# A change to a kernel

A Trainium2 kernel in raw Bass. Each change is traced through the code before it is run; then its result is given, and at the end why.

## The inputs

From the reference program:

~~~python
kernel_name = 'mk_xattn_ffn_d4_seqx_r8_f6d955'
~~~

The reference program's inputs, by name, type and shape:

~~~text
x: float32 [4, 512, 128]
ctx_1024: float32 [4, 32, 128]
mask_Bx1xS2_if1: int32 [4, 1, 32]
mask_BxSxS2_if1: int32 [4, 512, 32]
L0_xattn_Wq: float32 [128, 128]
L0_xattn_Wk: float32 [128, 128]
L0_xattn_Wv: float32 [128, 128]
L0_xattn_Wo: float32 [128, 128]
L0_ffn_gate_w: float32 [128, 8]
L0_ffn_fc_w: float32 [8, 128, 512]
L0_ffn_proj_w: float32 [8, 512, 128]
L1_xattn_Wq: float32 [128, 128]
L1_xattn_bq: float32 [128]
L1_xattn_Wk: float32 [128, 128]
L1_xattn_bk: float32 [128]
L1_xattn_Wv: float32 [128, 128]
L1_xattn_bv: float32 [128]
L1_ffn_Wr: float32 [128, 8]
L1_ffn_br: float32 [8]
L1_ffn_W1: float32 [8, 128, 256]
L1_ffn_b1: float32 [8, 256]
L1_ffn_W2: float32 [8, 256, 128]
L1_ffn_b2: float32 [8, 128]
L2_xattn_Wq: float32 [128, 1024]
L2_xattn_Wkv: float32 [128, 2048]
L2_xattn_Wout: float32 [1024, 128]
L2_xattn_bout: float32 [128]
L2_ffn_w1: float32 [512, 128]
L2_ffn_conv_w: float32 [512, 1, 3]
L2_ffn_conv_b: float32 [512]
L2_ffn_w2: float32 [128, 512]
L3_xattn_Wq: float32 [128, 128]
L3_xattn_bq: float32 [128]
L3_xattn_Wk: float32 [128, 128]
L3_xattn_bk: float32 [128]
L3_xattn_Wv: float32 [128, 128]
L3_xattn_bv: float32 [128]
L3_xattn_Wo: float32 [128, 128]
L3_xattn_bo: float32 [128]
L3_ffn_w_gate: float32 [128, 8]
L3_ffn_w_gate_up: float32 [8, 128, 1024]
L3_ffn_w_down: float32 [8, 512, 128]
~~~

## The kernel

This version passes the check below. Parts that the changes do not touch are left out, as marked.

~~~python
from contextlib import ExitStack
import concourse.bass as bass
from concourse import mybir
F32 = mybir.dt.float32
F32R = mybir.dt.float32r
BF16 = mybir.dt.bfloat16
I32 = mybir.dt.int32
ACT = mybir.ActivationFunctionType
ALU = mybir.AluOpType
AX = mybir.AxisListType
P = 128
B, S, D = 4, 512, 128
# ... lines 13 to 19 left out
GT = TILES // GROUPS
GB = B // GROUPS
E, TOPK = 8, 2
# ... lines 23 to 38 left out
MOVES = TOPK * GT
# ... lines 40 to 52 left out
PIECES = 8
PT_TILES = TILES // PIECES
# ... lines 55 to 66 left out
def build(nc, p0, p1, p3, cols, rows, bias, x, mask0, mask3, fc0, pj0, fc1, pj1, fc3, pj3,
          wkv, wq2, wout2, w1t, w2t, cw, out):
    ctx = ExitStack()
    with ctx:
        def sb(name, shape, dt):
            return ctx.enter_context(nc.sbuf_tensor(name, shape, dt))
        def sem(name):
            return ctx.enter_context(nc.semaphore(name))
# ... lines 75 to 83 left out
        bank = [ctx.enter_context(nc.psum_tensor(f"bank{i}", [P, 512], F32)) for i in range(8)]
        ident = sb("ident", [P, P], F32)
        ones_row = sb("ones_row", [1, P], F32)
        ones_bf = sb("ones_bf", [P, P], BF16)
# ... lines 88 to 239 left out
        sum16 = sb("sum16", [P, HL], F32)
        amax = sb("amax", [P, TILES], F32)
        qscale = sb("qscale", [P, TILES], F32)
        qinv = sb("qinv", [P, TILES], F32)
        zmax = sb("zmax", [P, 2], F32)
        zscale = sb("zscale", [P, 2], F32)
        zinv = sb("zinv", [P, TILES], F32)
        in_w0, in_mask0 = (
            sem(n) for n in ("in_w0", "in_mask0"))
        in_x = [sem(f"in_x{g}") for g in range(GROUPS)]
        in_experts = [sem(f"in_experts{i}") for i in range(len(MOE))]
        const_ready, pool_chain, dve_chain = (
            sem(n) for n in ("const_ready", "pool_chain", "dve_chain"))
        xn_ready = sem("xn_ready")
        setup_mm, setup_evac, m_evac, ctx4_ready, mrow_ready = (
            sem(n) for n in ("setup_mm", "setup_evac", "m_evac", "ctx4_ready", "mrow_ready"))
        xt_mm, xt_ready = (
            sem(n) for n in ("xt_mm", "xt_ready"))
        s_mm, s_sub, s_exp, pt_mm, pt_ready = (
            sem(n) for n in ("s_mm", "s_sub", "s_exp", "pt_mm", "pt_ready"))
        o_mm, o_norm, ot_mm, ot_ready, wo_mm, x_added = (
            sem(n) for n in ("o_mm", "o_norm", "ot_mm", "ot_ready", "wo_mm", "x_added"))
        lg_mm, both_ready, rank_mm, routed, dl_ready, ex_ready = (
            sem(n) for n in ("lg_mm", "both_ready", "rank_mm", "routed", "dl_ready", "ex_ready"))
        scattered = [sem(f"scattered{i}") for i in range(3)]
        table_ready, table_mm = (sem(n) for n in ("table_ready", "table_mm"))
        x_loaded = [sem(f"x_loaded{i}") for i in range(RING)]
        ex_t, ex_xc, ex_w, ex_up, ex_act, ex_dn, ex_y = (
            sem(n) for n in ("ex_t", "ex_xc", "ex_w", "ex_up", "ex_act", "ex_dn", "ex_y"))
        stored = sem("stored")
        in_w1, in_w3, in_col, in_row, in_bias, in_rows, in_mask3, in_l2, in_ff2 = (
            sem(n) for n in ("in_w1", "in_w3", "in_col", "in_row", "in_bias", "in_rows", "in_mask3", "in_l2", "in_ff2"))
        s1_mm, s1_evac, s2_mm, s2_evac, s2_act, r_mm, r_evac = (
            sem(n) for n in ("s1_mm", "s1_evac", "s2_mm", "s2_evac", "s2_act", "r_mm", "r_evac"))
        a1_s, a1_sub, a1_exp, a1_p, a1_pt, a1_ptc, a1_o, a1_added = (
            sem(n) for n in ("a1_s", "a1_sub", "a1_exp", "a1_p", "a1_pt", "a1_ptc", "a1_o", "a1_added"))
        x2_n, x2_t, x2_xl, x2_q, x2_m, x2_e, x2_o, x2_ot, x2_otc, x2_y, x2_yc, x2_mm, x2_added = (
            sem(n) for n in ("x2_n", "x2_t", "x2_xl", "x2_q", "x2_m", "x2_e", "x2_o", "x2_ot", "x2_otc", "x2_y", "x2_yc",
                             "x2_mm", "x2_added"))
        fs_sum, fs_mm, fs_ready = (sem(n) for n in ("fs_sum", "fs_mm", "fs_ready"))
        f2_xq, f2_xt, f2_xh, f2_xl, f2_h, f2_z, f2_zq, f2_qt, f2_qtc, f2_dn, f2_added = (
            sem(n) for n in ("f2_xq", "f2_xt", "f2_xh", "f2_xl", "f2_h", "f2_z", "f2_zq", "f2_qt", "f2_qtc",
                             "f2_dn", "f2_added"))
        ex_mul = sem("ex_mul")
        experts_known = sem("experts_known")
        bias_split, bias_out, rows_out, in_key_rows, sel_ready, fs_read, r_read = (
            sem(n) for n in ("bias_split", "bias_out", "rows_out", "in_key_rows", "sel_ready", "fs_read", "r_read"))
        pads_ready, dest_ready, half_done = (sem(n) for n in ("pads_ready", "dest_ready", "half_done"))
        pads_out, in_cb = (sem(n) for n in ("pads_out", "in_cb"))
        y_put = [sem(f"y_put{i}") for i in range(YRING)]
        y_loaded = [sem(f"y_loaded{i}") for i in range(PIECES)]
        first_added, out_ready = (sem(n) for n in ("first_added", "out_ready"))
        mfill_clear, bias_clear, cb_clear = (sem(n) for n in ("mfill_clear", "bias_clear", "cb_clear"))
        UP0, DOWN0 = WA[:, 0, :, :], WA[:, 1, :, :]
        UP1, DOWN1 = WC[:, :, 0:384], WC[:, :, 384:640]
        bias1 = UP1[:, :, 256:384].bitcast(BF16)
        GATE3, DOWN3, UP3 = WB[:, 0, :, :], WB[:, 1, :, :], WA[:, 0, :, :]
        mask3_i = WC[0:PARTS + K, :, :].rearrange("p e f -> p (e f)")[:, 0:B * S].bitcast(I32)
        bias2 = bias_rows[:, :].rearrange("i (e f) -> i e f", e=E)
        bias_flat = bias_dram.rearrange("i p c -> i (p c)")
        oT = wkv_s[:, INNER:2 * INNER].rearrange("p (c r) -> p c r", c=IC)
        kq = wkv_s[:, 0:INNER]
        rrow = vsum[0:B, 0:HK]
        rparts = attn2[0:B, 0:PARTS * HK // 2].bitcast(BF16).rearrange("b (i f) -> b i f", i=PARTS)
        zq = w1_s[:, :].bitcast(BF16).rearrange("p (i f) -> p i f", i=2)
        block = ctx.enter_context(nc.Block())
        @block.sync
        def _(sp):
            x_v = x.rearrange("(g t p) d -> g p t d", g=GROUPS, p=P)
            sp.dma_start(X[:, 0:GT, :], x_v[0]).then_inc(in_x[0], 16)
            sp.dma_start(w0[:, :], p0).then_inc(in_w0, 16)
            sp.dma_start(mask0_i[:, :, :], mask0).then_inc(in_mask0, 16)
            sp.dma_start(X[:, GT:TILES, :], x_v[1]).then_inc(in_x[1], 16)
            sp.dma_start(bias_s[:, :], bias).then_inc(in_bias, 16)
            sp.dma_start(col[:, :], cols).then_inc(in_col, 16)
            sp.dma_start(row[:, :], rows).then_inc(in_row, 16)
            sp.dma_start(w1[:, :], p1).then_inc(in_w1, 16)
            sp.dma_start(w3[:, :], p3).then_inc(in_w3, 16)
            def load_up(layer, dst, src):
                for e in range(E):
                    sp.dma_start(dst[:, e, :], src[e]).then_inc(in_experts[layer], 16)
            def load_down(layer, dst, src):
                for e in range(E):
                    sp.dma_start(dst[:, e, :].rearrange("p (c d) -> p c d", d=D),
                                 src[e].rearrange("(c p) d -> p c d", p=P)).then_inc(in_experts[layer], 16)
            sp.wait_ge(pads_ready, 2)
            for i in range((E * TILES + SPARE) // RING):
                e = i * RING // TILES
                sp.dma_start(xw_tiles[i * RING:(i + 1) * RING].rearrange("t p d -> p t d"),
                             pad_rows[:, e * RING:(e + 1) * RING, :]).then_inc(pads_out, 16)
            load_up(0, UP0, fc0)
            load_down(0, DOWN0, pj0)
            sp.wait_ge(pads_out, 16 * ((E * TILES + SPARE) // RING))
            def experts(layer):
                base = layer * SLOTS
                def load(t):
                    _, (at,) = nc.values_load_multi_w_load_instructions(
# ... lines 337 to 339 left out
                def results(g):
                    for s in range(YRING):
                        sp.wait_ge(y_put[s], 16 * (layer * uses(SLOTS, s, YRING) + uses((FIRST_DONE, SLOTS)[g], s, YRING)))
                    for i in range(g * PIECES // GROUPS, (g + 1) * PIECES // GROUPS):
                        piece = slice(i * PT_TILES, (i + 1) * PT_TILES)
                        sp.dma_start(YT[:, piece, :], yt_rows[layer][:, piece, :]).then_inc(y_loaded[i], 16)
                sp.wait_ge(experts_known, layer + 1)
                if layer:
                    sp.wait_ge(dest_ready, base)
                sp.wait_ge(scattered[0], 16 * MOVES * (layer + 1))
                for t in range(SLOTS):
                    if t == FIRST_ONLY:
                        sp.wait_ge(scattered[1], 16 * (MOVES // 2) * (layer + 1))
                    if t == THREE_ONLY:
                        sp.wait_ge(scattered[2], 16 * (MOVES // 2) * (layer + 1))
                    if t >= RING:
                        sp.wait_ge(dest_ready, base + t - RING + 1)
# ... lines 357 to 360 left out
                    if t == SLOTS - 2:
                        if layer:
                            sp.wait_ge(half_done, GROUPS * layer)
                        results(0)
                if layer == 0:
# ... lines 366 to 368 left out
                    sp.dma_start(Z[:, 0:TAPS, :], cw.unsqueeze(0).broadcast_to([P, TAPS, F2])).then_inc(in_ff2, 16)
# ... lines 370 to 399 left out
            for i in range(PIECES):
# ... lines 401 to 403 left out
            sp.wait_ge(stored, 16 * PIECES)
        @block.gpsimd
        def _(pool):
# ... lines 407 to 412 left out
            pool.tensor_copy(pad_rows[:, :, D + 1], number_i[:, :]).then_inc(pads_ready, 1)
# ... lines 414 to 417 left out
            pool.memset(ones_bf[:, :], 1.0)
# ... lines 419 to 435 left out
            link(pool.affine_select(out=before_bf[:, :], in_=ones_bf[:, :], compare_op=ALU.is_ge, fill=0.0,
                                    base=-1, pattern=[[1, P]], channel_multiplier=-1))
            bm = batch_mask[:, :].rearrange("p (b k) -> p b k", b=B)
            link(pool.affine_select(out=bm, in_=bm, compare_op=ALU.is_ge, fill=0.0,
                                    base=0, pattern=[[-K, B], [0, K]], channel_multiplier=1))
            link(pool.affine_select(out=bm, in_=bm, compare_op=ALU.is_ge, fill=0.0,
                                    base=K - 1, pattern=[[K, B], [0, K]], channel_multiplier=-1))
            link(pool.affine_select(out=late[:, :], in_=late[:, :], compare_op=ALU.is_ge, fill=0.0,
                                    base=-K, pattern=[[0, 1]], channel_multiplier=1))
            pool.iota(expert_i[:, :], [[-1, E]], base=E, channel_multiplier=0)
            pool.iota(token_i[:, :], [[TOPK * P, TILES]], base=0, channel_multiplier=TOPK)
            pool.iota(place_row_i[:, :], [[1, SLOTS]], base=E * TILES - USED, channel_multiplier=0).then_inc(const_ready, 1)
            pool.wait_ge(const_ready, 1)
            pool.tensor_copy(prefer[:, :], expert_i[:, :])
            pool.tensor_copy(ident_bf[:, :], ident[:, :])
            for scan in (cum_a[:, :], cum_b[:, :], ahead_a[:, :, :, :], ahead_b[:, :, :, :]):
                ins = pool.memset(scan, 0.0)
            link(ins)
            pool.sem_inc(const_ready, 1)
            def scatter(layer, group, tile, choice):
                pool.wait_ge(const_ready, 3)
                pool.wait_ge(routed, GROUPS * layer + (2 if group else 1))
                pool.indirect_dma_start(
                    out=xw_dram, out_offset=bass.IndirectOffsetOnAxis(ap=slot_i[:, choice, tile:tile + 1], axis=0),
                    in_=XW[:, tile, :], in_offset=None).then_inc(scattered[group], 16)
            def put(layer, t):
                s = t % YRING
                pool.wait_ge(dest_ready, layer * SLOTS + t + 1)
                pool.wait_ge(ex_y, layer * SLOTS + t + 1)
                if t >= RING:
                    r = (t - RING) % YRING
                    pool.wait_ge(y_put[r], 16 * (layer * uses(SLOTS, r, YRING) + uses(t - RING + 1, r, YRING)))
                if t == 0 and layer:
                    pool.wait_ge(half_done, GROUPS * layer)
                pool.indirect_dma_start(
                    out=yt_dram, out_offset=bass.IndirectOffsetOnAxis(ap=dest_i[:, t:t + 1], axis=0),
                    in_=Y[:, s, :], in_offset=None).then_inc(y_put[s], 16)
            def pause(layer, layers):
                if layer in layers:
                    link(pool.memset(M[:, 1, :], 0.0))
            def experts(layer):
                if layer == 0:
                    pool.wait_ge(pads_out, 16 * ((E * TILES + SPARE) // RING))
                pool.wait_ge(routed, GROUPS * layer + 1)
                for tile in range(GT):
                    scatter(layer, 0, tile, 0)
                if layer == 1:
                    pool.wait_ge(a1_o, B)
                for tile in range(GT):
                    scatter(layer, 0, tile, 1)
                pool.wait_ge(scattered[0], 16 * MOVES * (layer + 1))
                pool.wait_ge(routed, GROUPS * layer + 2)
                for tile in range(GT, GT + GT // 2):
                    for choice in range(TOPK):
                        scatter(layer, 1, tile, choice)
                        pause(layer, (0, 2))
                for t in range(SLOTS):
                    put(layer, t)
                    if t < GT // 2:
                        for choice in range(TOPK):
                            pause(layer, (2,))
                            scatter(layer, 2, GT + GT // 2 + t, choice)
                        pause(layer, (2,))
            pool.memset(UP1[:, :, 256:384], 0.0).then_inc(bias_clear, 1)
            link(pool.memset(score_rows[:, :, :], 0.0))
            pool.affine_select(out=score_rows[:, :, :].rearrange("p b (h k) -> p (b h) k", h=H),
                               in_=score_rows[:, :, :].rearrange("p b (h k) -> p (b h) k", h=H),
                               compare_op=ALU.not_equal, fill=1.0, base=-PARTS, pattern=[[0, B * H], [-1, K]],
                               channel_multiplier=1).then_inc(sel_ready, 1)
            pool.wait_ge(xn_ready, TILES)
            pool.tensor_copy(token_f[:, :], token_i[:, :])
            link(pool.tensor_copy(place_row[:, :], place_row_i[:, :]))
            link(pool.iota(number_i[:, 0:SEGMENTS], [[0, KINDS], [1, E]], base=0, channel_multiplier=0))
            pool.tensor_copy(value[:, 1, :], number_i[:, 0:SEGMENTS])
            link(pool.tensor_copy(expert_no[:, :], number_i[:, 0:SEGMENTS]))
            pool.tensor_scalar(home[:, :], expert_no[:, 0:E], float(TILES * P), None, ALU.mult)
            link(pool.tensor_scalar(tile_home[:, :], expert_no[:, :], float(TILES), -float(E * TILES - USED), ALU.mult, ALU.add))
            link(pool.iota(number_i[:, 0:1], [[0, 1]], base=0, channel_multiplier=1))
            pool.tensor_copy(place_no[:, :], number_i[:, 0:1])
            link(pool.memset(ends[:, 0, :], 0.0))
            pool.sem_inc(const_ready, 1)
            pool.wait_ge(s_mm, TILES)
            pool.memset(bias2[:, :, :].rearrange("p e d -> p (e d)").bitcast(F32), 0.0).then_inc(bias_clear, 1)
            experts(0)
            pool.wait_ge(ex_dn, SLOTS)
            pool.memset(cb[:, :].bitcast(F32), 0.0).then_inc(cb_clear, 1)
            experts(1)
            experts(2)
        @block.scalar
        def _(act):
            def evac_xt(n, batches=range(B)):
                for q in batches:
                    act.wait_ge(xt_mm, turn_of(n, q) + 1)
                    act.activation(XT[:, q * BT:(q + 1) * BT, :], bank[4 + q][:, :].rearrange("p (t c) -> p t c", c=P),
                                   ACT.Copy).then_inc(xt_ready, 1)
            def setup(i):
# ... lines 532 to 704 left out
        def _(dve):
# ... lines 706 to 746 left out
            def mask_row():
                dve.wait_ge(in_mask0, 16)
                dve.wait_ge(mfill_clear, 1)
                dve.tensor_scalar(mrow, mask0_i[:, :, :].unsqueeze(2).broadcast_to([1, B, H, K]),
# ... lines 751 to 759 left out
            def keys(i, b):
                dve.tensor_tensor(kbd[:, b, :, :], kT[:, b, :].unsqueeze(1).broadcast_to([P, H, K]),
                                  head_mask[:, :].unsqueeze(2).broadcast_to([P, H, K]), ALU.mult).then_inc(setup_evac, 1)
# ... lines 763 to 767 left out
            def third_keys(t):
                if t == 1:
                    link(dve.memset(bq_cols[:, :, :], 0.0))
                    link(dve.tensor_copy(bq_cols[:, :, :].rearrange("p a b -> p (a b)")[:, 0::B + 1], bq3.broadcast_to([P, B])))
# ... lines 772 to 774 left out
            def values(i):
                dve.wait_ge(setup_mm, (i + 1) * (B + 2))
                for b in range(B):
                    v = bank[3][:, b * P:(b + 1) * P].rearrange("p (c h d) -> p c h d", c=HC, h=HPC)
                    dve.tensor_tensor(VB[:, b, :, 0:HPC * DK].rearrange("p c (h d) -> p c h d", h=HPC), v,
                                      chunk_mask[:, :].unsqueeze(1).unsqueeze(3).broadcast_to([P, HC, HPC, DK]), ALU.mult)
                    ins = dve.tensor_copy(VB[:, b, :, HPC * DK:VW], chunk_mask[:, :].unsqueeze(1).broadcast_to([P, HC, HPC]))
                ins.then_inc(setup_evac, 1)
            def attention(a):
                for s in range(TILES + 6):
                    if s < TILES:
# ... lines 786 to 788 left out
                        dve.tensor_tensor(PR[:, s % 2, :].rearrange("p (h k) -> p h k", h=H), sc,
                                          smax[:, s % 2, :].unsqueeze(2).broadcast_to([P, H, K]),
# ... lines 791 to 801 left out
                    if 0 <= j < TILES:
# ... lines 803 to 805 left out
                        dve.tensor_tensor(ON[:, j % 2, :].rearrange("p (c h d) -> p c h d", c=HC, h=HPC),
                                          o[:, :, 0:HPC * DK].rearrange("p c (h d) -> p c h d", h=HPC),
                                          rsum[:, j % 2, :].rearrange("p (c h) -> p c h", c=HC).unsqueeze(3)
                                          .broadcast_to([P, HC, HPC, DK]), ALU.mult).then_inc(o_norm, 1)
# ... lines 810 to 818 left out
            def choices(layer, g):
# ... lines 820 to 823 left out
                if layer == 1:
                    link(dve.tensor_tensor(lg[:, :, :], logits, br_all[:, :].unsqueeze(1).broadcast_to(flat), ALU.add))
                else:
                    link(dve.tensor_copy(lg[:, :, :], logits))
                pref = prefer[:, :].unsqueeze(1).broadcast_to(flat)
                def first_of_max(src, mx, onehot):
                    link(dve.tensor_reduce(mx[:, :], src, AX.X, ALU.max))
                    link(dve.tensor_tensor(cand[:, :, :], src, mx[:, :].unsqueeze(2).broadcast_to(flat), ALU.is_equal))
                    link(dve.tensor_tensor(cand[:, :, :], cand[:, :, :], pref, ALU.mult))
                    link(dve.tensor_reduce(c1[:, :], cand[:, :, :], AX.X, ALU.max))
                    link(dve.tensor_tensor(onehot[:, :, :], cand[:, :, :], c1[:, :].unsqueeze(2).broadcast_to(flat),
# ... lines 835 to 848 left out
                dve.tensor_tensor(dl[:, :, :], lg[:, :, :], m1[:, :].unsqueeze(2).broadcast_to(flat), ALU.subtract)
                dve.tensor_tensor(de[:, :], m2[:, :], m1[:, :], ALU.subtract).then_inc(dl_ready, 1)
            def places(layer, g):
# ... lines 852 to 857 left out
                link(dve.tensor_tensor(place[:, :, :], rank, first[:, :].unsqueeze(1).broadcast_to(flat), ALU.add))
# ... lines 859 to 862 left out
                count = bank[2 * g + 1][:, GT * E:(GT + 2) * E].rearrange("p (i e) -> p i e", e=E)
                if g == 0:
                    first_counts(count[:, 1, :])
                else:
                    table(layer, count)
            FLOOR = -0.5 + 0.5 / P
            CEIL = (P - 1) / P - 0.5 + 0.5 / P
            def first_counts(count):
                link(dve.tensor_copy(c8[:, :], count))
# ... lines 872 to 876 left out
            def table(layer, count):
                link(dve.tensor_tensor(c1216[:, :, :], count, c8[:, :].unsqueeze(1).broadcast_to([P, 2, E]), ALU.add))
# ... lines 879 to 898 left out
                link(dve.tensor_tensor(found[rows, :, :], value[rows, :, :],
                                       below[rows, :].unsqueeze(1).broadcast_to([SLOTS, 2, SEGMENTS]), ALU.mult))
                link(dve.tensor_reduce(entry[rows, :], found[rows, :, :], AX.X, ALU.add))
                dve.tensor_tensor(entries[rows, :, :], ident[rows, rows].unsqueeze(1).broadcast_to([SLOTS, 2, SLOTS]),
                                  entry[rows, :].unsqueeze(2).broadcast_to([SLOTS, 2, SLOTS]), ALU.mult).then_inc(table_ready, 1)
# ... lines 904 to 926 left out
            def experts(layer, ups):
                base = layer * SLOTS
                width = ups[0].shape[2]
                def weights(t):
                    _, (e,) = nc.values_load_multi_w_load_instructions(
# ... lines 932 to 937 left out
                def destinations(t):
                    s = t % RING
                    dve.wait_ge(ex_t, base + t + 1)
                    dve.tensor_scalar(dest_i[:, t:t + 1], xrow[s][:, D:D + 1], eid_f[:, t:t + 1], xrow[s][:, D + 1:D + 2],
                                      ALU.is_equal, ALU.add).then_inc(dest_ready, 1)
# ... lines 943 to 952 left out
                for t in range(SLOTS):
# ... lines 954 to 965 left out
                    if t == SLOTS - 3:
                        for i in range(PIECES // GROUPS):
                            add_results(layer, i)
                dve.sem_inc(half_done, 1)
            def third_values(t):
                if t == RING + 1:
# ... lines 972 to 974 left out
                    dve.sem_inc(r_read, 1)
# ... lines 976 to 984 left out
            def convolution(t):
# ... lines 986 to 1006 left out
                if 0 <= j < TAPS:
# ... lines 1008 to 1010 left out
                    if j == TAPS - 1:
                        dve.sem_inc(fs_ready, 1)
            def add_results(layer, i):
                dve.wait_ge(y_loaded[i], 16 * (layer + 1))
# ... lines 1015 to 1019 left out
                if layer == 2:
                    dve.sem_inc(out_ready, 1)
            def combine_second(layer, c):
                for i in range(PIECES // GROUPS, PIECES):
                    dve.wait_ge(y_loaded[i], 16 * (layer + 1))
# ... lines 1025 to 1028 left out
                if c == TOPK - 1:
                    dve.sem_inc(half_done, 1)
            def combine_pieces():
                for i in range(PIECES // GROUPS, PIECES):
                    dve.wait_ge(y_loaded[i], 16 * 3)
# ... lines 1034 to 1041 left out
            def attention1_softmax(g):
# ... lines 1043 to 1048 left out
                link(dve.tensor_tensor(PR[:, 1, columns].rearrange("p (b t k) -> p b t k", b=GB, t=BT),
                                       bank[0][:, columns].rearrange("p (b t k) -> p b t k", b=GB, t=BT),
                                       r1[:, g * GB:(g + 1) * GB, :].unsqueeze(2).broadcast_to([P, GB, BT, K]), ALU.add))
                link(dve.tensor_reduce(top, pr, AX.X, ALU.max))
                dve.tensor_tensor(sc, pr, top.unsqueeze(2).broadcast_to([P, GT, K]), ALU.subtract).then_inc(a1_sub, 1)
# ... lines 1054 to 1056 left out
                dve.tensor_tensor(pr, sc, total.unsqueeze(2).broadcast_to([P, GT, K]), ALU.mult).then_inc(a1_p, 1)
# ... lines 1058 to 1105 left out
            def masked_tokens(batches):
                for b in batches:
                    t = b * BT
                    ins = dve.tensor_tensor(X[:, t + 1:t + BT, :], X[:, t + 1:t + BT, :],
                                            U[:, b, :].unsqueeze(1).broadcast_to([P, BT - 1, D]), ALU.add)
                link(ins)
            def xattn2():
# ... lines 1113 to 1139 left out
                link(dve.tensor_tensor(e16[:, :, :], e16[:, :, :],
                                       sum16[:, :].unsqueeze(1).broadcast_to([P, 2, HL]), ALU.mult))
# ... lines 1142 to 1144 left out
                dve.tensor_tensor(heads(attn2[:, :]), heads(vall[:, :]),
                                  s16[:, :].unsqueeze(2).broadcast_to([P, HL, DL]), ALU.mult)
                link(dve.tensor_tensor(heads(kq), heads(vsum[:, :]),
                                       e16[:, 1, :].unsqueeze(2).broadcast_to([P, HL, DL]), ALU.mult))
# ... lines 1149 to 1222 left out
            dve.memset(pad_rows[:, :, D], -1.0).then_inc(pads_ready, 1)
# ... lines 1224 to 1226 left out
            dve.wait_ge(in_w0, 16)
            dve.wait_ge(const_ready, 1)
            first_keys()
            dve.tensor_copy(ctx4[:, :, :, :], ctxT.rearrange("p (b k) -> p b k", b=B).unsqueeze(2)
                            .broadcast_to([P, B, HPC, K])).then_inc(ctx4_ready, 1)
            dve.wait_ge(in_x[1], 16)
            for t in half(1):
                ins = dve.bn_stats(stats[:, t, :], X[:, t, :])
            link(ins)
            ln_aggregate(everything)
            mask_row()
            ln_rstd(TILES)
            ln_scale(everything, XNR[:, :, :], xn_ready)
            values(0)
            split_biases()
            attention(0)
            dve.wait_ge(const_ready, 3)
            for g in range(GROUPS):
                router(0, g)
            XN0, XN1 = XNR[:, 0:GT, :], XNR[:, GT:TILES, :]
            experts(0, [UP0])
            layer_norm(half(0), XN0, xn_ready)
            attention1_softmax(0)
            attention1_add(0)
            layer_norm(half(0), XN0, xn_ready)
            combine_second(0, 0)
            choices(1, 0)
            combine_second(0, 1)
            places(1, 0)
            layer_norm(half(1), XN1, xn_ready)
            shares(1, 0)
            attention1_softmax(1)
            attention1_add(1)
            layer_norm(half(1), XN1, xn_ready)
            router(1, 1)
            dve.wait_ge(in_rows, 48)
            experts(1, [UP1])
            xattn2()
            ffn2()
            attention(1)
            for g in range(GROUPS):
                router(2, g)
            experts(2, [GATE3, UP3])
# ... lines 1270 to 1275 stand in the diff
                ev = i * (B + 1)
                for b in range(B):
                    pe.wait_ge(setup_evac, ev + b + 1)
                    if b >= 2:
                        pe.wait_ge(m_evac, i * B + b - 1)
                    pe.matmul(bank[1 + i + b % 2][:, :], wq, kbd[:, b, :, :].rearrange("p h k -> p (h k)"),
                              start=True, stop=True).then_inc(setup_mm, 1)
            def values(i, wv):
                pe.wait_ge(ctx4_ready, 1)
                for b in range(B):
                    dst = bank[3][:, b * P:(b + 1) * P]
                    ins = pe.matmul(dst, ctx4[:, b, :, :].rearrange("p h k -> p (h k)"), wv, start=True, stop=(i == 0))
                    if i:
                        ins = pe.matmul(dst, ones_row[:, :], bv3, start=False, stop=True)
                ins.then_inc(setup_mm, 1)
            def key_rows():
                for b in range(B):
                    ins = pe.matmul(bank[2][0:B, :], bq_cols[:, b, :], kbd[:, b, :, :].rearrange("p h k -> p (h k)"),
                                    start=(b == 0), stop=(b == B - 1))
                ins.then_inc(r_mm, 1)
            def setup1():
                pe.wait_ge(s_sub, TILES)
                pe.wait_ge(pt_ready, TILES)
                pe.wait_ge(in_w1, 16)
                pe.wait_ge(in_w3, 16)
                pe.wait_ge(in_col, 16)
                pe.wait_ge(in_row, 16)
                pe.matmul(bank[0][:, P:2 * P], wk3, ctxT, start=True, stop=True).then_inc(setup_mm, 1)
                pe.matmul(bank[0][:, 0:P], wk1, ctxT, start=True, stop=True).then_inc(s1_mm, 1)
                for b in range(B):
                    dst = bank[3][0:K, b * D:(b + 1) * D]
                    pe.matmul(dst, ctxT[:, b * K:(b + 1) * K], wv1, start=True, stop=False)
                    ins = pe.matmul(dst, ones_row[:, 0:K], bv1, start=False, stop=True)
                ins.then_inc(s1_mm, 1)
                pe.wait_ge(s1_evac, 1)
                keys = kT[:, :, :].rearrange("p b k -> p (b k)")
                pe.matmul(bank[1][:, 0:P], wq1, keys, start=True, stop=True).then_inc(s1_mm, 1)
                pe.matmul(bank[2][:, 0:P], bq1.broadcast_to([P, P]), keys, start=True, stop=True)
                pe.matmul(bank[2][:, P:P + E], ones_row[:, :], br1, start=True, stop=True).then_inc(s1_mm, 1)
            def attention1_scores(n, g):
                for j in range(g * GT, (g + 1) * GT):
                    b = j // BT
                    pe.wait_ge(xt_ready, turn_of(n, b) + 1)
# ... lines 1319 to 1329 left out
                    pe.wait_ge(a1_ptc, b + 1)
                    for j in range(BT):
                        ins = pe.matmul(bank[4 + b][:, j * D:(j + 1) * D], PT1[:, b * BT + j, :], V1[:, b, :],
                                        start=True, stop=True)
                    ins.then_inc(a1_o, 1)
            def setup2(r):
                if r == 0:
                    key_rows()
                    values(1, wv3)
                elif r == 1:
                    pe.wait_ge(fs_sum, 1)
                    pe.wait_ge(r_read, 1)
                    pe.matmul(bank[2][:, 0:2], ones_f[:, :], wmean[:, 0, 0:2], start=True, stop=True).then_inc(fs_mm, 1)
                elif r in (2, 3):
                    pe.wait_ge(in_l2, 48)
                    pe.wait_ge(fs_read, 1)
                    pe.wait_ge(setup_evac, 2 * (B + 1))
                    for c in range(2):
                        at = (r - 2) * INNER + c * 512
                        pe.wait_ge(s2_act, 2 * (r - 2))
                        ins = pe.matmul(bank[2 + c][:, :], ctxT, wkv_s[:, at:at + 512], start=True, stop=True)
                    ins.then_inc(s2_mm, 1)
                elif r == 4:
                    pe.wait_ge(s2_act, 4)
                    for c in range(2):
                        ins = pe.matmul(bank[2 + c][:, :], batch_mask[:, :], vall[:, c * 512:(c + 1) * 512], start=True, stop=True)
                    ins.then_inc(s2_mm, 1)
                elif r == 5:
                    pe.wait_ge(s2_act, 6)
                    for c in range(IC):
                        ins = pe.transpose(bank[2 + c // 4][:, c % 4 * P:(c % 4 + 1) * P], vsum[:, c * P:(c + 1) * P], ident[:, :])
                    ins.then_inc(s2_mm, 1)
                elif r == 6:
                    pe.wait_ge(s2_act, 8)
                    for c in range(IC):
                        ins = pe.matmul(bank[2][:, 0:D], attn2[:, c * P:(c + 1) * P], wout_s[:, c, :],
                                        start=(c == 0), stop=(c == IC - 1))
                    ins.then_inc(s2_mm, 1)
                elif r == 7:
                    pe.wait_ge(s2_evac, 1)
                    for b in range(B):
                        dst = bank[3][:, b * D:(b + 1) * D]
                        pe.matmul(dst, ident[:, b * K:b * K + 1].broadcast_to([P, P]), vo[:, :], start=True, stop=False)
                        ins = pe.matmul(dst, ones_row[:, :], bout2, start=False, stop=True)
# ... lines 1374 to 1379 stand in the diff
                ins.then_inc(x2_t, 1)
                pe.wait_ge(x2_xl, 1)
                pe.wait_ge(m_evac, 2 * B)
# ... lines 1383 to 1388 stand in the diff
                for c in range(IC):
                    ins = pe.transpose(bank[2 + c // 4][:, c % 4 * P:(c % 4 + 1) * P], attn2[:, c * P:(c + 1) * P], ident[:, :])
                    if c % 4 == 3:
                        ins.then_inc(x2_ot, 1)
                dst = bank[4][:, 0:B * K]
                for c in range(IC):
                    pe.wait_ge(x2_otc, c // 4 + 1)
                    pe.matmul(dst, wout_s[:, c, :], oT[:, c, :], start=(c == 0), stop=False)
                pe.matmul(dst, bout2, ones_row[:, :], start=False, stop=True).then_inc(x2_y, 1)
                pe.wait_ge(x2_yc, 1)
                pe.wait_ge(s2_evac, 2)
# ... lines 1400 to 1405 stand in the diff
                        pe.wait_ge(f2_xl, b)
                    pe.wait_ge(f2_xq, GB * (BT - 1) + b + 1 if b < GB else TILES)
                    for j in range(BT):
                        ins = pe.transpose(bank[6][:, j * P:(j + 1) * P], XQ[:, b * BT + j, :], ident[:, :])
                    ins.then_inc(f2_xt, 1)
                def up(i):
                    b, at = i // BT, i % BT * P
                    pe.wait_ge(f2_xl, b + 1)
                    if i >= 4:
                        pe.wait_ge(f2_z, i - 3)
                    dst = bank[i % 4][:, :]
                    for j in range(TAPS):
                        for k, (v, w) in enumerate(((xqh, w1c_h), (xqh, w1c_l), (xql, w1c_h))):
                            pe.matmul(dst, v[:, b % 2, at + j:at + j + P], w[:, j, :], start=(j == 0 and k == 0), stop=False)
                    pe.matmul(dst, first_bf[:, :], cb[:, :], start=False, stop=True).then_inc(f2_h, 1)
                def turn(i):
                    pe.wait_ge(f2_zq, i + 1)
                    if i >= 2:
                        pe.wait_ge(f2_qtc, i - 1)
                    zb = bank[4 + i % 2][:, 0:F2 // 2].bitcast(BF16)
                    for c in range(F2C):
                        ins = pe.transpose(zb[:, c * P:(c + 1) * P], zq[:, i % 2, c * P:(c + 1) * P], ident_bf[:, :])
                    ins.then_inc(f2_qt, 1)
                def down(p):
                    if p:
                        pe.wait_ge(f2_added, 2 * p)
                    for i in (2 * p, 2 * p + 1):
                        pe.wait_ge(f2_qtc, i + 1)
                        for c in range(F2C):
                            ins = pe.matmul(bank[7][:, i % 2 * D:(i % 2 + 1) * D], zqT[:, i % 2, c, :], w2q[:, c, :],
                                            start=(c == 0), stop=(c == F2C - 1))
                    ins.then_inc(f2_dn, 1)
                pe.wait_ge(fs_ready, 1)
                pe.wait_ge(in_cb, 16)
                pe.wait_ge(const_ready, 2)
                turn_x(0)
                for p in range(TILES // 2 + 2):
                    if p % 2 == 0 and p // 2 + 1 < B:
                        turn_x(p // 2 + 1)
                    if p < TILES // 2:
                        up(2 * p)
                    if p >= 2:
                        down(p - 2)
                    if p < TILES // 2:
# ... lines 1450 to 1530 left out
            def ranks(layer, g):
                pe.wait_ge(both_ready, layer * GROUPS + g + 1)
                rank = bank[2 * g + 1][:, 0:GT * E]
                count = bank[2 * g + 1][:, GT * E:(GT + 2) * E].rearrange("p (i e) -> p i e", e=E)
                pe.matmul(rank, before_bf[:, :], both[:, g, :, :].rearrange("p t e -> p (t e)"), start=True, stop=False)
                pe.matmul(rank, ones_bf[:, :], ahead_a[:, g, PAD - 1:-1, :].rearrange("p t e -> p (t e)"),
                          start=False, stop=True)
                pe.matmul(count, ones_bf[:, :], ahead_a[:, g, PAD + GT // 2 - 1::GT // 2, :],
# ... lines 1539 to 1544 left out
                for g in range(GROUPS):
                    logits(n, g, gate_w)
                for g in range(GROUPS):
                    ranks(layer, g)
                table(layer)
            def experts(layer, up, dn):
                L = MOE[layer]
                nc_f = L["f"] // P
                base = layer * SLOTS
                done = ex_mul if L["up"] > L["f"] else ex_act
                done_base = 0 if L["up"] > L["f"] else base
                def id_of(t):
                    _, values = nc.values_load_multi_w_load_instructions(
                        eid_i[0:1, bass.ds(t, 1)], engines=[mybir.EngineType.PE], min_val=0, max_val=E - 1,
                        skip_runtime_bounds_check_because="the numbers are clamped where they are made", bass_reorder=False)
                    return values[0]
                def tr_x(t, s4, turn):
                    pe.wait_ge(x_loaded[s4], 16 * (layer * uses(SLOTS, s4)) + 16 * (turn + 1))
                    pe.transpose(bank[4 + s4 % 2][:, 0:P], xrow[s4][:, 0:D], ident[:, :]).then_inc(ex_t, 1)
                def up_mm(t, s4, first=False):
                    pe.wait_ge(ex_xc, t + base + 1)
                    pe.wait_ge(ex_w, t + base + 1)
                    if not first:
                        pe.wait_ge(done, t + (done_base - 1))
                    for k in range(len(up)):
                        for c in range(nc_f):
                            dst = bank[2 * k + s4 % 2][:, c * P:(c + 1) * P]
                            at = k * L["f"] + c * P
                            ins = pe.matmul(dst, wcur[:, s4, at:at + P], xT[s4 % 2][:, :], start=True, stop=not L["bias"])
                            if L["bias"]:
                                ins = pe.matmul(dst, wcur[:, s4, 256:384].bitcast(BF16)[:, c * P:(c + 1) * P],
                                                first_bf[:, :], start=False, stop=True)
                    ins.then_inc(ex_up, 1)
                def dn_mm(t, s4, e, first=False, last=False):
                    if last:
                        pe.wait_ge(done, t + done_base + 1)
                    if not first:
                        pe.wait_ge(ex_y, t + (base - 1))
                    y = bank[6 + s4 % 2][:, 0:D]
                    for c in range(nc_f):
                        ins = pe.matmul(y, hT[s4][:, c, :], dn[:, bass.ds(e, 1), c * P:(c + 1) * P].rearrange("p a d -> p (a d)"),
                                        start=(c == 0), stop=(c == nc_f - 1 and not L["bias"]))
                    if L["bias"]:
                        ins = pe.matmul(y, first_bf[:, :], bias2[:, bass.ds(e, 1), :].rearrange("p a f -> p (a f)"),
# ... lines 1589 to 1594 stand in the diff
                tr_x(2, 2, 0)
                up_mm(1, 1, first=True)
                def round_of(i, steps, first=False):
                    t = RING * i
                    for u in range(steps):
                        e = id_of(t + u)
                        tr_x(t + u + 3, (u + 3) % RING, i + (u + 3) // RING)
                        up_mm(t + u + 2, (u + 2) % RING)
                        dn_mm(t + u, u, e, first=first and u < 2)
                round_of(0, RING, first=layer == 0)
                if layer == 1:
                    for i in range(1, ROUNDS):
                        setup2(i - 1)
                        round_of(i, RING)
                else:
                    with pe.Fori(1, ROUNDS) as i:
                        round_of(i, RING)
                round_of(ROUNDS, STEPS % RING)
                up_mm(SLOTS - 1, (SLOTS - 1) % RING)
                for t in range(STEPS, SLOTS):
                    dn_mm(t, t % RING, id_of(t), last=True)
            pe.wait_ge(const_ready, 1)
            pe.wait_ge(in_w0, 16)
# ... lines 1618 to 1623 stand in the diff
            router(0, 1, gate0)
# ... lines 1625 to 1647 stand in the diff
            attention(1, 4)
            router(2, 5, gate3)
            pe.wait_ge(in_experts[2], 16 * 3 * E)
            experts(2, [GATE3, UP3], DOWN3)
def kernel(**inputs):
    import numpy as _np
    import concourse.bacc as _bacc
    from concourse import mybir as _mybir
    from concourse.bass_utils import run_bass_kernel_spmd as _run
    a = {k: _np.asarray(v) for k, v in inputs.items()}
    ctxT = a["ctx_1024"].reshape(-1, 128).T
    columns = [a[k][:, None] for k in ("L1_xattn_bq", "L1_xattn_bk", "L3_xattn_bq", "L3_xattn_bk")]
    arrays = {
        "p0": _np.concatenate([ctxT, a["L0_xattn_Wk"].T, a["L0_xattn_Wq"], a["L0_xattn_Wv"].T, a["L0_xattn_Wo"].T,
                               a["L0_ffn_gate_w"]], axis=1),
        "p1": _np.concatenate([a["L1_xattn_Wk"].T, a["L1_xattn_Wq"], a["L1_xattn_Wv"].T, a["L1_ffn_Wr"]], axis=1),
        "p3": _np.concatenate([a["L3_xattn_Wk"], a["L3_xattn_Wq"].T, a["L3_xattn_Wv"], a["L3_xattn_Wo"],
                               a["L3_ffn_w_gate"]], axis=1),
        "cols": _np.concatenate(columns, axis=1),
        "rows": _np.concatenate([a["L1_xattn_bv"], a["L3_xattn_bv"], a["L2_xattn_bout"],
                                 a["L1_ffn_br"]])[None],
        "bias": _np.concatenate([a["L1_ffn_b1"].reshape(-1), a["L1_ffn_b2"].reshape(-1),
                                 a["L2_ffn_conv_b"], a["L3_xattn_bo"]]).reshape(128, -1),
        "x": a["x"].reshape(-1, 128),
        "mask0": a["mask_Bx1xS2_if1"].reshape(1, 4, 32),
        "mask3": a["mask_BxSxS2_if1"].reshape(-1, 32).T,
        "fc0": a["L0_ffn_fc_w"],
        "pj0": a["L0_ffn_proj_w"],
        "fc1": a["L1_ffn_W1"],
        "pj1": a["L1_ffn_W2"],
        "fc3": a["L3_ffn_w_gate_up"],
        "pj3": a["L3_ffn_w_down"],
        "wkv": a["L2_xattn_Wkv"],
        "wq2": a["L2_xattn_Wq"],
        "wout2": a["L2_xattn_Wout"],
        "w1t": a["L2_ffn_w1"].T,
        "w2t": a["L2_ffn_w2"].T,
        "cw": a["L2_ffn_conv_w"][:, 0, :].T,
    }
    nc = _bacc.Bacc("TRN2", target_bir_lowering=False, num_devices=1)
    args, maps = [], {}
    for name, v in arrays.items():
        v = _np.ascontiguousarray(v)
        maps[f"in_{name}_dram"] = v
# ... lines 1692 to 1696 left out
~~~

## The check

Each version is built for the chip and then run in the instruction-level simulator with its race detector on. The run must end, and the outputs must be finite and agree with the reference within bounds. A version can fail by a data race, a semaphore race, a deadlock, NaN or inf, wrong values, a read of memory that it has not written, or a refusal by the build. The simulator fills memory that was never written with NaN and refuses most reads of bytes that still belong to an earlier tile.

## Change 1, to the kernel above

~~~diff
--- before.py
+++ after.py
@@ -1270,6 +1270,10 @@
             combine_pieces()
         @block.tensor
         def _(pe):
+            def warm(count, unread):
+                for _ in range(count):
+                    pe.matmul(bank[unread][:, :], ones_bf[:, :], ones_bf[:, :].unsqueeze(1).broadcast_to([P, 4, P]),
+                              start=True, stop=True)
             def keys(wk):
                 pe.matmul(bank[0][:, 0:P], wk, ctxT, start=True, stop=True).then_inc(setup_mm, 1)
             def setup(i, wq):
@@ -1374,6 +1378,8 @@
                     ins.then_inc(s2_mm, 1)
             def xattn2():
                 pe.wait_ge(ex_y, 2 * SLOTS)
+                pe.wait_ge(y_loaded[PIECES - 1], 16 * 2)
+                warm(26, 7)
                 for b in range(B):
                     pe.wait_ge(x2_n, b + 1)
                     ins = pe.transpose(bank[6][:, b * K:(b + 1) * K], XNR[0:K, b, :], ident[0:K, 0:K])
@@ -1383,6 +1389,7 @@
                 for c in range(2):
                     ins = pe.matmul(bank[c][:, :], XL[:, :], wq_s[:, c * 512:(c + 1) * 512], start=True, stop=True)
                 ins.then_inc(x2_q, 1)
+                warm(32, 7)
                 pe.wait_ge(x2_o, 1)
                 pe.wait_ge(setup_evac, 2 * (B + 1))
                 pe.wait_ge(r_evac, 1)
@@ -1400,6 +1407,7 @@
                 for b in range(B):
                     ins = pe.transpose(bank[5][0:K, b * D:(b + 1) * D], XL[:, b * K:(b + 1) * K], ident[:, :])
                 ins.then_inc(x2_mm, 1)
+                warm(32, 7)
             def ffn2():
                 def turn_x(b):
                     if b:
@@ -1589,6 +1597,9 @@
                                         start=False, stop=True)
                     ins.then_inc(ex_dn, 1)
                 pe.wait_ge(experts_known, layer + 1)
+                if layer != 1:
+                    pe.wait_ge(scattered[0], 16 * (MOVES * layer + MOVES - 4))
+                    warm(22, 7)
                 tr_x(0, 0, 0)
                 tr_x(1, 1, 0)
                 up_mm(0, 0, first=True)
@@ -1618,6 +1629,7 @@
             keys(wk0)
             setup(0, wq0)
             values(0, wv0)
+            warm(8, 7)
             transposes(0)
             pe.wait_ge(mrow_ready, 1)
             attention(0, 0)
@@ -1625,23 +1637,34 @@
             pe.wait_ge(s1_evac, 5)
             pe.wait_ge(in_experts[0], 16 * 2 * E)
             experts(0, [UP0], DOWN0)
+            warm(6, 3)
             transposes(2, range(GB))
             attention1_scores(2, 0)
+            warm(10, 3)
             attention1_values(0)
+            warm(20, 3)
             logits(3, 0, gate1)
+            warm(16, 3)
             ranks(1, 0)
             setup(1, wq3)
+            warm(14, 0)
             transposes(2, range(GB, B))
             attention1_scores(2, 1)
+            warm(12, 5)
             attention1_values(1)
+            warm(20, 5)
             logits(3, 1, gate1)
+            warm(16, 5)
             ranks(1, 1)
+            warm(20, 5)
             table(1)
+            warm(10, 5)
             pe.wait_ge(in_rows, 48)
             pe.wait_ge(in_experts[1], 16 * 2 * E)
             experts(1, [UP1], DOWN1)
             xattn2()
             ffn2()
+            warm(20, 0)
             transposes(4)
             pe.wait_ge(in_key_rows, 16)
             pe.wait_ge(mrow_ready, 2)
~~~

### Trace

1. The diff, hunk by hunk.
 - `warm(count, unread)` is new: it issues `count` matmuls over all 512 columns of `bank[unread]`, with `ones_bf` as both operands and no increment.
 - `xattn2` gains a wait on `y_loaded[PIECES - 1]` for 32, then `warm(26, 7)`, `warm(32, 7)` after `x2_q`, and `warm(32, 7)` after `x2_mm`.
 - `experts` gains, for layers 0 and 2, a wait on `scattered[0]` for `16 * (MOVES * layer + MOVES - 4)` and `warm(22, 7)`.
 - The main sequence gains `warm(8, 7)` in setup, warms on bank 3, one on bank 0, warms on bank 5, and `warm(20, 0)` after `ffn2`.

2. Is the operand legal and written? `ones_bf` is `[P, P]` BF16 in SBUF. The moving view is `[P, 4, P]` with a step of 0, which is 512 columns. The Trainium skill's tensor engine page allows a 128×512 moving operand, and 512 fp32 is exactly one 2 KiB bank. The output view is 2-D and the moving view 3-D, but both hold 512 elements per partition. The kernel's `count` matmul shows that a multi-dimensional moving view is taken, although its output has the same rank. No printed line refuses the difference in rank. `pool.memset(ones_bf[:, :], 1.0)` precedes the linked `affine_select` that reads it and the later `iota` that raises `const_ready`. PE waits for `const_ready` 1 before its first warm. Lines 419 to 435 between them are left out, so the exact link after the memset is not visible.

3. `warm(8, 7)` stands after `values(0, wv0)` and before `transposes(0)`. Setup uses banks 0 to 3. The first visible reader of bank 7 is `evac_xt`, which reads `bank[4 + q]` after `xt_mm`, raised by later matmuls on the same engine. Matmuls complete in program order, so the warm is finished before the data lands. This closes.

4. Bank 3 after `experts(0)`: does anyone still read it? Layer 0 has one `up`, so `bank[2 * k + s4 % 2]` reaches banks 0 and 1 only, and `dn_mm` uses 6 and 7. Setup1's values in bank 3 were waited for by `pe.wait_ge(s1_evac, 5)`. The layer 0 ranks in `bank[2 * g + 1]` with g = 1 were consumed before `experts_known`. `setup(1, wq3)` writes `bank[1 + i + b % 2]`, banks 2 and 3, but only after the last bank 3 warm. `ranks(1, 0)` uses bank 1. No reader is left, on the printed lines.

5. Bank 0 in `warm(14, 0)`: the g = 0 scores there were read by `attention1_softmax(0)`, and `attention1_values(0)` waits `a1_ptc`, downstream of that. The g = 1 scores are written afterwards by PE itself. The place of the logits is left out; if it is bank 0, `choices(1, 0)` copies them to `lg` before the `both_ready` on which `ranks(1, 0)` waits. This closes for either place.

6. Bank 5 in the second half: it held batch 1 of attention 1, `bank[4 + b]` with b = 1. Its reader `attention1_add(0)` comes before the layer norm and choices that `ranks(1, 0)` waited on. Batches 2 and 3 use banks 6 and 7. The bank written by `table(1)` is not printed, so `warm(10, 5)` after it cannot be closed fully; no printed line puts the table in bank 5.

7. Bank 7 in `xattn2`: the last `dn_mm` outputs there are read before `ex_y`, and `pe.wait_ge(ex_y, 2 * SLOTS)` precedes the warm. The printed writers in `xattn2` and `setup2` use banks 0 to 6. `ffn2` first writes bank 7 in `down(0)`, later on the same engine. `warm(20, 0)` after `ffn2`: bank 0 is written by `up` at i = 0, 4, 8, 12. `turn(15)` requires `f2_zq` 16, downstream of the reads of all sixteen `up` results. Both close.

8. The wait on `y_loaded[PIECES - 1]` for 32: does it deadlock or meet mixed increments? One DMA per layer raises it by 16, in `results(1)`. The layer 1 load comes long after the layer 0 load was consumed by `combine_second(0, ...)`, so 32 can mean only both complete. The load depends on `y_put`, which depends on `ex_y`, already complete on PE's side. Nothing printed makes it depend on `x2_t`. This closes.

9. `pe.wait_ge(scattered[0], 16 * (MOVES * layer + MOVES - 4))`: which increments meet it? `MOVES = TOPK * GT`, with GT = 8 from 16 tiles in two groups, is 16. For layer 0 the target is 16 * 12 = 192, and for layer 2 it is 16 * 44 = 704. The pool program issues eight scatters for choice 0 and eight for choice 1, each `.then_inc(scattered[group], 16)` on the same `scattered[0]`. Between them there is only `if layer == 1: pool.wait_ge(a1_o, B)`, which layers 0 and 2 skip. The first completion wait is for the full `16 * MOVES * (layer + 1)`, that is 256 or 768.

10. So up to sixteen DMAs are in flight on one semaphore, and the new wait sits at the twelfth of sixteen. Does queue order fix which twelve? The skill's DMA page says that participating engines finish independently and post +1 each, and that two DMAs in flight sharing a semaphore let a wait pass through the later DMA's early increments. SWDGE posts from all 16 engines. The count 192 can be met by the first twelve scatters, or by partial counts of all sixteen. That is a wait which different increments can meet, on every schedule where the pool runs ahead; nothing in its loop holds it back.

11. Is a wrong value a consequence? The wait guards only `warm`, which reads no scattered rows. The loads of the rows are on `sp`, behind `pe.wait_ge(x_loaded...)` and the full count `sp.wait_ge(scattered[0], 16 * MOVES * (layer + 1))`. So values stay right, but the check counts a semaphore race itself as a failure. The other printed waits on semaphores shared by several DMAs ask for full totals: `in_experts` for `16 * 2 * E`, `pads_out` for its whole count, `scattered[1]` and `scattered[2]` for `MOVES // 2` per layer. Separate semaphores such as `in_x[0]` and `in_x[1]` keep partial counts out. The new wait is the first printed one in the middle of a batch.

12. Deadlock at that wait: `experts_known` is already met, and the scatters need only `routed`, `const_ready` and earlier work, so 192 and 704 are reached without PE. Bank 7 before layers 0 and 2 has passed through router work whose transposed data was evacuated. No hang appears.

13. Weighing: the bank writes close except for the unseen place of the table. The partial wait on `scattered[0]` is met first, ahead of the layer 0 experts, and is ambiguous with unordered DMA completions. The forecast is a semaphore race; the remaining doubt is whether the detector treats one pool queue's DMAs as ordered.

Verdict before the run: it fails with a semaphore race (chance of passing: 36 in 100).

### Result

The version failed with a semaphore race.

~~~text
SemaphoreRace: PE (I-8138) waits for semaphore $135 scattered0 >= 192, which can be met by Pool (I-1409) (incremented it to 16), Pool (I-1414) (incremented it to 32), Pool (I-1419) (incremented it to 48), Pool (I-1424) (incremented it to 64), Pool (I-1429) (incremented it to 80), Pool (I-1434) (incremented it to 96), Pool (I-1439) (incremented it to 112), Pool (I-1444) (incremented it to 128), Pool (I-1449) (incremented it to 144), Pool (I-1454) (incremented it to 160), Pool (I-1459) (incremented it to 176), Pool (I-1464) (incremented it to 192) and also by Pool (I-1429) (incremented it to 80), Pool (I-1434) (incremented it to 96), Pool (I-1439) (incremented it to 112), Pool (I-1444) (incremented it to 128), Pool (I-1449) (incremented it to 144), Pool (I-1454) (incremented it to 160), Pool (I-1459) (incremented it to 176), Pool (I-1464) (incremented it to 192), Pool (I-1469) (incremented
~~~

## Trying a fix

Step 10 found it: PE's `scattered0 >= 192` is met by Pool's first twelve scatters, I-1409 to I-1464, or by a set beginning at I-1429, where the message is cut after I-1469. Only a full batch is unambiguous, so the wait must count all `MOVES` scatters.

~~~diff
--- before.py
+++ after.py
@@ -1599,5 +1599,5 @@
                 pe.wait_ge(experts_known, layer + 1)
                 if layer != 1:
-                    pe.wait_ge(scattered[0], 16 * (MOVES * layer + MOVES - 4))
+                    pe.wait_ge(scattered[0], 16 * MOVES * (layer + 1))
                     warm(22, 7)
                 tr_x(0, 0, 0)
~~~

The targets become 256 and 768, the totals that `sp` and `pool` already await. Every scatter of the layer is needed to reach them, and `pool` issues the next layer's scatters only after its own full wait. The scatters need nothing from the PE work behind the wait, so no deadlock is added. The doubt left is a hidden bank fault at a warm whose neighbours are left out, chiefly `warm(10, 5)` after `table(1)`. Chance of passing: 88 in 100.

The patched version passed the check.

The run confirms that the full count clears the `scattered0` race and shows no second fault in the simulator; the patched version was not run on a chip. The patch cures the fault. It gives up the warm's overlap with the last scatters. "Every scatter of the layer" is false: only group 0's sixteen raise `scattered[0]`. "Only a full batch is unambiguous" and "must count all `MOVES`" are also false: a separate semaphore for the first twelve, or a Pool wait for them before it issues the other four, would do.

## Why change 1 failed

The deciding rule is in the message and agrees with the Trainium skill's DMA page: DMAs in flight on one semaphore complete unordered, so a partial count names no particular ones. It holds even where the wait guards only `warm`, which reads nothing but `ones_bf`. At the full count no scatter of the batch can be missing, and later increments follow Pool's own wait for that count.

On a chip the failing wait should do no harm (not run): 192 cannot be reached before at least twelve scatters are issued, and row loads sit behind `sp.wait_ge(scattered[0], 16 * MOVES * (layer + 1))`. That full count, without a mid-batch wait, protected the original kernel.

The trace in hindsight. Step 10 decided it, with the arithmetic of step 9. Step 11 has two faults. The first is that the loads are "behind `pe.wait_ge(x_loaded...)`"; that wait is PE's, in `tr_x`, after the loads, and what holds them is the full-count `sp` wait. The second is that not all the other printed waits on shared DMA semaphores ask for full totals: `tr_x` waits for `x_loaded[s4]` turn by turn, and `put` and `results(0)` wait for running counts of `y_put`. Those are kept apart by ring waits before a slot is used again, such as the `y_put[r]` wait in `put` (the values of `RING` and `YRING` are left out) and the `dest_ready` wait on `sp`; the scatters on `scattered[0]` have no such wait between them. The doubt of step 13, whether one Pool queue's DMAs count as ordered, is settled by the message for their increments of `scattered[0]`: those do not. The patched version keeps `warm(10, 5)` and the `ones_bf` operands, so the open points of steps 2 and 6 raise no objection in the simulator. Step 2's link after the memset, step 6's table bank, step 8's call of `results(1)` and step 12's router evacuation rested on left-out lines.

To carry over. When a change adds a wait on a DMA semaphore, count the DMAs that may be in flight on it: a threshold below the full total of an unordered batch is ambiguous, even if the wait only times filler work. Wait for the full total, give the part its own semaphore, or order the rest of the batch after the part has completed or after the wait.
